# A change to a kernel

A Trainium2 kernel in raw Bass for eight cores. Each change is traced through the code before it is run; then its result is given, and at the end why.

## The inputs

The reference program's inputs, by name, type and shape, before any split over the cores:

~~~text
x: float32 [8, 256, 128]
ctx_1024: float32 [8, 256, 128]
g_xattn: float32 [4]
g_ffn: float32 [4]
L0_xattn_igate_kernel: float32 [384, 4]
L0_xattn_igate_bias: float32 [4]
L0_xattn_fgate_kernel: float32 [384, 4]
L0_xattn_fgate_bias: float32 [4]
L0_xattn_rms_scale: float32 [32]
L0_ffn_router_w: float32 [128, 8]
L0_ffn_w1: float32 [8, 128, 512]
L0_ffn_b1: float32 [8, 512]
L0_ffn_w2: float32 [8, 512, 128]
L0_ffn_b2: float32 [8, 128]
L0_ffn_gamma: float32 [8, 128]
L0_ffn_beta: float32 [8, 128]
L1_xattn_Wq: float32 [128, 128]
L1_xattn_Wk: float32 [128, 128]
L1_xattn_Wv: float32 [128, 128]
L1_ffn_router_w: float32 [32, 128]
L1_ffn_router_bias: float32 [32]
L1_ffn_gate_w: float32 [32, 128, 128]
L1_ffn_up_w: float32 [32, 128, 128]
L1_ffn_down_w: float32 [32, 128, 128]
L1_ffn_sgate_w: float32 [512, 128]
L1_ffn_sup_w: float32 [512, 128]
L1_ffn_sdown_w: float32 [128, 512]
L2_xattn_Wq: float32 [128, 128]
L2_xattn_Wkv: float32 [16, 128]
L2_xattn_Wc: float32 [128, 128]
L2_ffn_q_w: float32 [128, 128]
L2_ffn_q_b: float32 [128]
L2_ffn_k_w: float32 [128, 64]
L2_ffn_k_b: float32 [64]
L2_ffn_v_w: float32 [128, 64]
L2_ffn_v_b: float32 [64]
L2_ffn_o_w: float32 [128, 128]
L2_ffn_o_b: float32 [128]
L2_ffn_router_w: float32 [128, 8]
L2_ffn_router_b: float32 [8]
L2_ffn_w1: float32 [8, 128, 256]
L2_ffn_b1: float32 [8, 256]
L2_ffn_w2: float32 [8, 256, 128]
L2_ffn_b2: float32 [8, 128]
L3_xattn_Wq: float32 [128, 128]
L3_xattn_bq: float32 [128]
L3_xattn_Wk: float32 [128, 128]
L3_xattn_bk: float32 [128]
L3_xattn_Wv: float32 [128, 128]
L3_xattn_bv: float32 [128]
L3_ffn_gate_w: float32 [8, 128]
L3_ffn_lb_bias: float32 [8]
L3_ffn_w1: float32 [8, 128, 128]
L3_ffn_w2: float32 [8, 128, 128]
L3_ffn_cfc: float32 [128, 128]
L3_ffn_cproj: float32 [128, 128]
~~~

## The kernel

This version passes the check below. Parts that the changes do not touch are left out, as marked.

~~~python
from contextlib import ExitStack
import numpy as np
import concourse.bass as bass
from concourse import mybir
F32 = mybir.dt.float32
F16 = mybir.dt.float16
BF16 = mybir.dt.bfloat16
U32 = mybir.dt.uint32
ALU = mybir.AluOpType
ACT = mybir.ActivationFunctionType
X_AXIS = mybir.AxisListType.X
CORES = 8
P = 128
N, D = 256, 128
T = N // P
NHEAD = 16
BLK = 32
HG = P // BLK
GROUPS = NHEAD // HG
# ... lines 20 to 22 left out
SHIFT = 1024.0
G_SCALE = 1024.0
W_SCALE = 64.0
# ... lines 26 to 31 stand in the diff
class Steps:
    def __init__(self, sem):
        self.sem, self.n = sem, 0
    def inc(self, ins):
        ins.then_inc(self.sem, 1)
        self.n += 1
    def link(self, eng, ins):
        ins.then_inc(self.sem, 1)
        self.n += 1
# ... lines 41 to 54 stand in the diff
    st.link(dve, nc.vector.reciprocal(k.std[:, :], k.std[:, :]))
    for t in range(T):
        nc.vector.tensor_scalar(k.xn[:, t, :], k.x[:, t, :], k.mv[:, t, 0:1], k.std[:, t:t + 1],
                                ALU.subtract, ALU.mult).then_inc(k.ln_xn, 1)
    for p in prep:
        p.vector(dve)
def ln_std(nc, k, act, i):
    act.wait_ge(k.ln_var, i + 1)
    nc.scalar.activation(k.std[:, :], k.mv[:, :, 1], ACT.Sqrt, bias=k.ln_eps[:, 0:1]).then_inc(k.ln_std, 1)
def warm_up(nc, k, products, bank=5):
# ... lines 65 to 85 left out
class Loads:
# ... lines 87 to 105 left out
    def make_hi(self, nc, act, p, part=0, parts=1):
        _, _, n, at = self.pieces[p]
# ... lines 108 to 112 left out
        ins = nc.scalar.activation(piece, piece, ACT.Copy, scale=W_SCALE)
# ... lines 114 to 116 left out
        _, _, n, at = self.pieces[p]
        pool.wait_ge(self.s_hi, p + 1)
        for part in range(parts):
# ... lines 120 to 125 left out
    def sync(self, nc, sp, attentions):
# ... lines 127 to 145 left out
        sp.wait_ge(k.l0f_downs, 8)
        for name in ("l2f_dn", "l3f_dn"):
            self.whole(nc, sp, name, k.dn[name[:3]], d[name])
# ... lines 149 to 155 stand in the diff
    W3 = N + P
    SCALE = float(1.0 / np.sqrt(HD))
# ... lines 158 to 171 left out
    s_ctp, s_ctx, s_wkv, s_mask, s_g, s_a, s_abs, s_soft, s_top, s_em, s_ntop, s_tp, s_cols, s_v, s_st, s_lg, s_d, s_c, s_o, s_ss, s_rs = [
# ... lines 173 to 179 left out
    def tensor(pe):
# ... lines 181 to 206 left out
        def weigh(r):
            pe.wait_ge(s_c, r + 1)
            c = cT[r % 2]
            nc.tensor.matmul(out[:, 0, r, :], c[:, 0:P], Vm[:, 0, r, :], start=True, stop=True)
            nc.tensor.matmul(out[:, 1, r, :], c[:, P:N], Vm[:, 0, r, :], start=True, stop=False)
            nc.tensor.matmul(out[:, 1, r, :], c[:, N:W3], Vm[:, 1, r, :], start=False, stop=True).then_inc(s_o, 1)
        def turn(i, src):
            for t in range(T):
                at = NH * (2 * i + t)
                ins = nc.tensor.transpose(cols_psum[:, at:at + NH], src[:, t * P:(t + 1) * P], k.ident[0:NH, 0:NH])
            ins.then_inc(s_tp, 1)
# ... lines 218 to 240 left out
        st = k.act_steps
# ... lines 242 to 250 left out
        nc.scalar.activation(soft, e1, ACT.Ln, bias=1.0).then_inc(s_soft, 1)
# ... lines 252 to 277 left out
        st = k.dve_steps
# ... lines 279 to 315 left out
        at = k.attn[:, :, :].rearrange("p t (h e) -> p t h e", h=NH)
# ... lines 317 to 328 left out
class Feed:
    def __init__(self, nc, k, tag, ln, E, K, kind, router, bias=None, guard=None):
        self.nc, self.k, self.tag, self.ln, self.E, self.K, self.kind = nc, k, tag, ln, E, K, kind
        self.router, self.bias, self.guard = router, bias, guard
        self.s_xh, self.s_xl, self.s_logits, self.s_arg, self.s_exp, self.s_G = k.feed_sems
        self.at = ("l0f", "l1f", "l2f", "l3f").index(tag) + 1
        E, K = self.E, self.K
# ... lines 336 to 367 left out
        nc, st, E, K = self.nc, self.k.dve_steps, self.E, self.K
# ... lines 369 to 387 left out
        nc, k, st, E = self.nc, self.k, self.k.dve_steps, self.E
# ... lines 389 to 411 left out
        at = k.up_at[self.tag] + col
# ... lines 413 to 431 left out
    bank = lambda e, b: k.ps[:, b, 0:N]
# ... lines 433 to 469 left out
    def scalar(act):
        f.inputs_scalar(act, prep)
        f.exp_scalar(act)
        for e in range(E):
            if e >= R:
                act.wait_ge(s_dn, e - R + 1)
            for b in range(NF):
                i = e * NF + b
                act.wait_ge(s_up, i + 1)
                nc.scalar.activation(H[e % R][:, b, :], k.ps[:, b, 0:N], ACT.Gelu, bias=b1[:, i:i + 1],
                                     scale=1.0 / W_SCALE).then_inc(s_act, 1)
                if i % 2:
                    L.make_hi(nc, act, 4 + i // 8, i // 2 % 4, 4)
            if e == 2:
                act.wait_ge(s_gtp, 1)
                nc.scalar.activation(gT, k.ps[0:E, 6, 0:N], ACT.Copy).then_inc(s_gT, 1)
        nc.scalar.preload_act_table_set("sqrt_and_others")
# ... lines 487 to 504 left out
        st = k.dve_steps
# ... lines 506 to 546 left out
class Gated:
    LAGS = {"swiglu": (5, 4, 4), "gelu": (3, 2, 1), "relu2": (4, 4, 4)}
    def __init__(self, nc, k, tag, kind, gi, units, shared, feed, b1=None, b2=None, make=(), ln=None, src=None, done=None):
        self.done = done
# ... lines 551 to 558 left out
        self.at = ("l1f", "l2f", "l3f").index(tag) + 1
# ... lines 560 to 639 left out
        for bank, blocks in banks:
# ... lines 641 to 652 left out
    def scalar(self, act):
# ... lines 654 to 656 left out
        for s in self.steps():
            if s < U:
                bank, n = self.banks(s)[0][0], self.cols(s)
# ... lines 660 to 713 left out
        nc, k, st, E = self.nc, self.k, self.k.dve_steps, self.f.E
# ... lines 715 to 718 left out
        nc, k, f, st, U = self.nc, self.k, self.f, self.k.dve_steps, len(self.units)
# ... lines 720 to 749 left out
    def tensor(pe):
        ln_tensor(nc, k, pe, ln, prep)
        g.tensor(pe)
    def scalar(act):
        g.f.inputs_scalar(act, prep)
        g.scalar(act)
    def pool(pool):
        g.pool(pool)
    def vector(dve):
        ln_vector(nc, k, dve, ln, prep)
        g.f.pads_vector(dve)
        g.f.inputs_vector(dve)
        g.vector(dve)
# ... lines 763 to 765 left out
def values_copy(nc, k, a, bank):
    for t in range(T):
        ins = nc.scalar.activation(a.V[:, t, :, 0:a.dv], values_psum(k, a, bank, t), ACT.Copy)
    return ins
class ContextKeys:
    def __init__(self, nc, k, a, part, bank):
        self.nc, self.k, self.a, self.part, self.bank = nc, k, a, part, bank
        self.s_p, self.s_hi, self.s_packed = a.key_sems[:3]
        self.groups = [(g, k.ps[:, bank, c:c + N]) for g, c in ((2 * part, 0), (2 * part + 1, N))] if part < 2 else None
    def tensor(self, pe):
        nc, k, a = self.nc, self.k, self.a
        pe.wait_ge(k.loads.s[a.in_sem], 16)
        if self.groups:
            for g, out in self.groups:
                ins = nc.tensor.matmul(out, a.w["k"][:, g * P:(g + 1) * P], k.ctxT[:, :], start=True, stop=True)
        else:
            for t in range(T):
                out = k.ps[:, self.bank, t * P:(t + 1) * P]
                ins = nc.tensor.matmul(out, k.ctxT[:, t * P:(t + 1) * P], a.w["v"], start=True, stop=a.bias_v is None)
                if a.bias_v is not None:
                    ins = nc.tensor.matmul(out, k.ones[0:1, :], a.bias_v[0:1, :], start=False, stop=True)
        ins.then_inc(self.s_p, 1)
# ... lines 788 to 804 left out
    def vector(self, dve):
        nc, k, a = self.nc, self.k, self.a
        if not self.groups:
            return
        dve.wait_ge(self.s_hi, self.part + 1)
        if a.after is not None:
            dve.wait_ge(a.after.s_place, a.PLACED)
        for g, kk in self.groups:
            hi = k.hi[:, 4 + g % 2, :]
            if a.bias is None:
                ins = nc.vector.scalar_tensor_tensor(a.K[:, g, :], hi, a.sign_k, kk, ALU.mult, ALU.add)
            else:
                ins = nc.vector.scalar_tensor_tensor(a.K[:, g, :], kk, a.bias[:, 4 + g:5 + g], hi, ALU.add, ALU.add)
        ins.then_inc(self.s_packed, 1)
class ContextChoice:
# ... lines 820 to 823 left out
    def tensor(self, pe):
        nc, k, a = self.nc, self.k, self.a
        pe.wait_ge(k.loads.s[a.in_sem], 16)
        for t in range(T):
            nc.tensor.matmul(self.kv[:, t, :], k.ctxT[:, t * P:(t + 1) * P], a.w["kv"], start=True, stop=True)
        nc.tensor.matmul(k.ps[:, self.banks[0], 0:N], a.w["full"], k.ctxT[:, :], start=True, stop=True).then_inc(self.s_p, 1)
    def spread(self, part):
        return self.k.Kc[:, :, :].rearrange("p t (j r) -> p t j r", j=HG)[:, :, :, 2 + 8 * part:10 + 8 * part]
    def keys(self):
        return self.kv[:, :, 0:8].unsqueeze(2).to_broadcast([P, T, HG, 8])
    def scalar(self, act):
        nc, k = self.nc, self.k
        act.wait_ge(k.s_fill, 3)
        act.wait_ge(self.s_p, 1)
        for part in (0, 2):
            nc.scalar.activation(self.spread(part), self.keys(), ACT.Copy)
        nc.scalar.activation(k.Vc[:, :, 0, :], self.kv[:, :, 8:16], ACT.Copy).then_inc(self.s_hi, 1)
        nc.scalar.activation(k.choice[:, :], k.ps[:, self.banks[0], 0:N], ACT.Copy).then_inc(self.s_hi, 1)
    def vector(self, dve):
        nc, k = self.nc, self.k
        dve.wait_ge(self.s_hi, 1)
        nc.vector.tensor_tensor(self.spread(1), self.keys(), self.spread(0), ALU.subtract)
        nc.vector.tensor_tensor(k.Vc[:, :, 1, :], self.kv[:, :, 8:16], k.Vc[:, :, 0, :], ALU.subtract)
        for a in self.biased:
            dve.wait_ge(k.loads.s[a.in_sem], 16)
# ... lines 849 to 857 stand in the diff
        self.w, self.K, self.V, self.in_sem, self.keys, self.bias, self.bias_v = w, K, V, in_sem, keys, bias, bias_v
# ... lines 859 to 868 stand in the diff
            self.key_sems = [k.sem(f"{tag}_keys_{n}") for n in ("projected", "hi", "packed", "placed")]
            self.s_place = self.key_sems[3]
            self.s_places = [self.s_place] * GROUPS
        if self.own:
            self.s_places = {g: k.sem(f"{tag}_keys_placed{g}") for g in self.DMA_PLACES}
# ... lines 874 to 884 stand in the diff
        return slice(BLK * j, BLK * (j + 1))
    def place_keys(self, nc, sp):
        k = self.k
        sp.wait_ge(k.s_fill, 3)
        for g in self.DMA_PLACES if self.own else range(GROUPS):
            if self.own:
                sp.wait_ge(self.s_prep, self.b_prep + g + 1)
            else:
                sp.wait_ge(self.key_sems[2], g // 2 + 1)
            for j in range(HG):
# ... lines 895 to 900 stand in the diff
        return self.k.ps[:, (7, 5, 4, 7)[g], N:2 * N]
    def proj(self, pe, g):
# ... lines 903 to 984 stand in the diff
            self.score_context(pe)
        for g in range(2 if self.keys == "ctx" else 3):
            self.proj(pe, g)
        if self.mqa:
            self.choose(pe)
# ... lines 990 to 1030 stand in the diff
        if self.bias is not None and g == 0:
            act.wait_ge(self.s_sb, 1)
        if self.bias is None:
            ins = nc.scalar.activation(k.hi[:, g, :], self.q_psum(g), ACT.Copy)
        else:
            ins = nc.scalar.activation(k.hi[:, g, :], self.q_psum(g), ACT.Identity, bias=self.signed[:, g:g + 1], scale=self.sign_q)
        if self.own:
            if g >= 2:
# ... lines 1039 to 1074 stand in the diff
        if self.bias is None:
            ins = nc.vector.scalar_tensor_tensor(k.Qs[:, g, :], k.hi[:, g, :], self.sign_q, self.q_psum(g), ALU.mult, ALU.add)
        else:
            ins = nc.vector.scalar_tensor_tensor(k.Qs[:, g, :], self.q_psum(g), self.bias[:, g:g + 1], k.hi[:, g, :], ALU.add, ALU.add)
        if self.own:
            ins = nc.vector.scalar_tensor_tensor(self.K[:, g, :], self.k_psum(g), self.bias[:, 4 + g:5 + g],
# ... lines 1081 to 1147 stand in the diff
            k.sem(f"{tag}_{x}") for x in ("context_scores", "onehot", "onehot_tp", "onehot_T", "selected", "chosen")]
        as_f16 = lambda u: k.P32[:, u, 0:N].bitcast(F16)
        self.oh = as_f16(0).rearrange("p (t m) -> p t m", t=T)
# ... lines 1151 to 1186 left out
        nc, k, st = self.nc, self.k, self.k.dve_steps
# ... lines 1188 to 1202 left out
def attention_stage(nc, k, a, add, prep=(), pieces=(), after=None):
    def tensor(pe):
        ln_tensor(nc, k, pe, a.ln, prep, after)
        a.tensor(pe)
    def scalar(act):
        ln_scalar(nc, k, act, a.ln, prep)
        a.scalar(act)
    def pool(pool):
        if pieces:
# ... lines 1212 to 1282 stand in the diff
    def vector(dve):
        ln_vector(nc, k, dve, a.ln, prep)
        a.vector(dve)
        g.f.pads_vector(dve)
        dve.wait_ge(lat.s_out, 1)
        nc.vector.tensor_tensor(k.xl[:, :], k.xnT[:, :], k.xh[:, :], ALU.subtract).then_inc(g.f.s_xl, 1)
        g.vector(dve)
# ... lines 1290 to 1300 left out
    out, at = {}, 0
# ... lines 1302 to 1305 left out
def program(nc, d, out):
    with ExitStack() as ctx:
        k = Ctx()
        k.d = d
        def sb(name, shape, dt=F32):
            return ctx.enter_context(nc.sbuf_tensor(name, shape, dt))
        k.sem = lambda name: ctx.enter_context(nc.semaphore(name))
        k.x, k.xn, k.ctx, k.attn = [sb(n, [P, T, D]) for n in ("x", "xn", "ctx", "attn")]
        k.xnT, k.ctxT, k.attnT = [sb(n, [P, N]) for n in ("xnT", "ctxT", "attnT")]
        k.xh, k.xl = sb("x_hi", [P, N], F16), sb("x_lo", [P, N], F16)
        k.stats, k.mv, k.std = sb("stats", [P, T, 6]), sb("mv", [P, T, 2]), sb("std", [P, T])
        k.early = sb("early", [P, sum(EARLY.values())])
        k.consts, k.ones = sb("consts", [P, sum(CONSTS.values())]), sb("ones", [1, P])
        k.Qs, k.hi = sb("Qs", [P, GROUPS, N], F16), sb("hi", [P, GROUPS + 2, N], F16)
# ... lines 1320 to 1322 left out
        k.ident, k.g_all, k.gate_w, k.gate_b, k.rms_w, k.mask, k.head_row = [e[n] for n in (
            "ident", "gates", "gate_w", "gate_b", "rms", "mask", "head_row")]
        k.signs, k.shift_rows, k.iota = e["signs"], e["shift"], e["iota"]
        k.gating = sb("gating", [P, 33 * P], F16)
        k.one_hot, k.identh = k.gating[:, 0:32 * P], k.gating[:, 32 * P:33 * P]
# ... lines 1328 to 1334 left out
        k.up_at, k.dn, at = {}, {}, [0, 0]
# ... lines 1336 to 1338 left out
        at = [0, 0]
# ... lines 1340 to 1343 left out
        k.KZ, context_keys = sb("KZ", [P, GROUPS, HG, N], F16), sb("K", [P, GROUPS, N], F16)
        k.Qaug, k.NM = sb("Qaug", [P, 2, N], F16), sb("NM", [P, 2, T, P], F16)
        k.choice, k.Kc, k.Vc = sb("choice", [P, N]), sb("Kc", [P, T, P], F16), sb("Vc", [P, T, 2, 8], F16)
        V8, V1 = sb("V8", [P, T, NHEAD, BLK]), sb("V1", [P, T, 1, BLK])
        k.P32, k.PH, k.PL = sb("P32", [P, 4, 1024]), sb("PH", [P, 4, 1024], F16), sb("PL", [P, 4, 1024], F16)
        own_keys = k.PL[:, 2:3, :].rearrange("p a (g n) -> p (a g) n", g=GROUPS)
        k.shift_zeros = k.NM[:, :, :, :].rearrange("p r t n -> p (r t n)")
        k.PH_f32, k.PL_f32 = [b[:, :, :].rearrange("p a b -> p (a b)").bitcast(F32) for b in (k.PH, k.PL)]
# ... lines 1352 to 1355 left out
        k.misc, k.small, k.idx_i = sb("misc", [P, 480]), sb("small", [P, 128]), sb("idx_i", [P, T * 8], U32)
        k.cmask = k.Qaug[:, :, :].rearrange("p r n -> p (r n)").bitcast(BF16)[:, 0:N + P]
        k.identb, k.tanh_g, k.mhalf = sb("identb", [P, P], BF16), sb("tanh_g", [P, 8]), sb("minus_half", [P, 8])
        k.ln_eps = sb("ln_eps", [P, 1])
        k.ps = ctx.enter_context(nc.psum_tensor("ps", [P, 8, 512], F32))
        k.ln_var, k.ln_std, k.ln_xn, k.ln_tp, k.ln_T = [k.sem("ln_" + n) for n in ("var", "std", "xn", "tp", "T")]
        k.s_fill, k.s_tanh, k.s_eps = [k.sem(n) for n in ("fill", "tanh", "eps")]
        k.l0f_downs, k.s_done, k.s_stored = k.sem("l0f_down"), k.sem("x_done"), k.sem("stored")
        k.dve_steps, k.act_steps = Steps(k.sem("dve_steps")), Steps(k.sem("act_steps"))
# ... lines 1365 to 1378 stand in the diff
        feed = [Feed(nc, k, "l1f", 3, 32, 4, "softmax_all", w["l1x"]["router"], w["l1x"]["router_b"], (ALU.max, 1e-12)),
                Feed(nc, k, "l2f", None, 8, 2, "softmax_all", w["l2m"]["router"], w["l2m"]["router_b"], (ALU.add, 1e-8)),
                Feed(nc, k, "l3f", 7, 8, 2, "sigmoid", w["l3x"]["router"], w["l3x"]["router_b"], (ALU.add, 1e-6))]
        latent = Latent(nc, k, att[2], w["l2m"]["out"], w["l2m"]["out_b"])
        gated = [Gated(nc, k, "l1f", "swiglu", 3, pairs(0, 36), (0, 1), feed[0], ln=3,
                       make=list(zip((4, 6, 8, 10, 12, 13, 14, 15, 16), range(l1 + 4, len(k.loads.pieces))))),
                 Gated(nc, k, "l2f", "gelu", 5, [(e,) for e in range(8)], (), feed[1], b1=w["l2m"]["b1"],
# ... lines 1386 to 1392 stand in the diff
                  projected_attention_stage(nc, k, att[1], 4, w["l2x"]["out"], att[2], late[1:2]),
                  latent_stage(nc, k, latent, gated[1], late[2:3]), attention_stage(nc, k, att[3], 6), gated_stage(nc, k, 7, gated[2])]
        with nc.Block() as block:
            @block.sync
            def _(sp):
                k.loads.sync(nc, sp, att)
                for t in range(T):
                    sp.wait_ge(k.s_done, t + 1)
                    sp.dma_start(out[t * P:(t + 1) * P, :], k.x[:, t, :]).then_inc(k.s_stored, 16)
# ... lines 1402 to 1432 left out
def joined(spec, parts):
    a = np.zeros((P, sum(spec.values())), np.float32)
    at = 0
    for name, width in spec.items():
        part = parts[name]
# ... lines 1438 to 1440 left out
def layouts(i):
# ... lines 1442 to 1465 left out
    o["early"] = joined(EARLY, dict(
        ident=np.eye(P), gates=np.repeat(np.stack([f(i["g_xattn"]), f(i["g_ffn"])], 1).reshape(1, 8), P, 0),
# ... lines 1468 to 1476 left out
    for part in range(2):
# ... lines 1478 to 1497 left out
    o["l2m"] = joined(L2M, dict(
        q=blocks(half(i["L2_ffn_q_w"]), 4), k=blocks(i["L2_ffn_k_w"], 4), v=f(i["L2_ffn_v_w"]),
        bias=bias_cols(half(i["L2_ffn_q_b"]), i["L2_ffn_k_b"], 4), bias_v=f(i["L2_ffn_v_b"]).reshape(1, -1), out=f(i["L2_ffn_o_w"]),
        out_b=f(i["L2_ffn_o_b"]).reshape(P, 1), router=f(i["L2_ffn_router_w"]), router_b=spread(i["L2_ffn_router_b"]),
        b1=hidden_cols(i["L2_ffn_b1"]), b2=f(i["L2_ffn_b2"])))
    o["l3x"] = joined(L3X, dict(
        q=blocks(i["L3_xattn_Wq"], 8), k=blocks(i["L3_xattn_Wk"], 8), v=f(i["L3_xattn_Wv"]),
        bias=bias_cols(i["L3_xattn_bq"], i["L3_xattn_bk"], 8), bias_v=f(i["L3_xattn_bv"]).reshape(1, -1),
# ... lines 1506 to 1522 left out
~~~

## The check

Each version is built for the chip and then run in the instruction-level simulator with its race detector on. The run must end, and the outputs must be finite and agree with the reference within bounds. A version can fail by a data race, a semaphore race, a deadlock, NaN or inf, wrong values, a read of memory that it has not written, or a refusal by the build. The simulator fills memory that was never written with NaN and refuses most reads of bytes that still belong to an earlier tile. The race detector takes semaphore waits and drains, with what follows from them, as order. Queue order serves between TensorE's matmuls and transposes, except in the row-tile case below; on another engine it does not order a compute instruction's write after an earlier compute instruction's read, whatever the distance. It also counts as data races, when nothing orders them, two engines on one PSUM bank and 32-partition quadrant, reads included; two matmuls from different row tiles of one tiling mode into one bank and quadrant; and two Pool instructions in which different Q7 cores both read or both write the same 16 partitions, the cores being counted from each operand's start partition. A wait on an engine's compute instruction covers its earlier compute instructions. Most reads of SBUF or PSUM bytes last written under another tensor's name are refused, padding included.

## Change 1, to the kernel above

~~~diff
--- before.py
+++ after.py
@@ -26,6 +26,7 @@
 WARM = (0, 9, 10, 9, 8, 2, 9, 13)
 WARM_TURNED = (0, 3, 2, 3, 2, 2, 2, 3)
 WARM_OUT = (4, 1)
+SPLIT_LN = (3, 5, 7)
 WARM_UP = 8
 PIECE = 1024
 RING = 4
@@ -41,14 +42,22 @@
         eng.wait_ge(self.sem, self.n)
 class Ctx:
     pass
+def ln_stats(nc, k, dve, t):
+    st = k.dve_steps
+    st.link(dve, nc.vector.bn_stats(k.stats[:, t, :], k.x[:, t, :]))
+    st.link(dve, nc.vector.bn_aggr(k.mv[:, t, :], k.stats[:, t, :]))
 def ln_vector(nc, k, dve, i, prep=()):
     st = k.dve_steps
-    for t in range(T):
-        ins = nc.vector.bn_stats(k.stats[:, t, :], k.x[:, t, :])
-        st.inc(ins)
-    dve.wait_ge(st.sem, st.n)
-    for t in range(T):
-        ins = nc.vector.bn_aggr(k.mv[:, t, :], k.stats[:, t, :])
+    if i in SPLIT_LN:
+        st.link(dve, nc.vector.bn_stats(k.stats[:, 1, :], k.x[:, 1, :]))
+        ins = nc.vector.bn_aggr(k.mv[:, 1, :], k.stats[:, 1, :])
+    else:
+        for t in range(T):
+            ins = nc.vector.bn_stats(k.stats[:, t, :], k.x[:, t, :])
+            st.inc(ins)
+        dve.wait_ge(st.sem, st.n)
+        for t in range(T):
+            ins = nc.vector.bn_aggr(k.mv[:, t, :], k.stats[:, t, :])
     ins.then_inc(k.ln_var, 1)
     dve.wait_ge(k.ln_var, i + 1)
     dve.wait_ge(k.ln_std, i + 1)
@@ -149,7 +158,7 @@
         for p in range(self.first["l2f"], len(self.pieces)):
             self.piece(nc, sp, p)
         attentions[2].place_keys(nc, sp)
-        sp.wait_ge(attentions[2].done, 1)
+        sp.wait_ge(k.attention_sems[-1], T * 3)
         attentions[3].place_keys(nc, sp)
 def mlstm(nc, k, prep):
     NH, HD = 4, 32
@@ -849,9 +858,10 @@
             nc.vector.tensor_scalar(a.signed[:, 0:4], a.bias[:, 0:4], a.sign_q, None, ALU.mult)
             nc.vector.tensor_scalar(a.signed[:, 4:8], a.bias[:, 4:8], a.sign_k, k.shift_rows, ALU.mult, ALU.add).then_inc(a.s_sb, 1)
 class Attention:
-    DMA_PLACES = (1, 2)
+    DMA_PLACES = (1, 2, 3)
     PLACED = 16 * NHEAD
     UNITS = 2 * GROUPS
+    LAG = 2
     def __init__(self, nc, k, n, tag, ln, kd, dv, scale, w, K, V, in_sem, keys, bias=None, bias_v=None, done=None):
         self.done, self.after = done, None
         self.nc, self.k, self.n, self.tag, self.ln, self.kd, self.dv, self.scale = nc, k, n, tag, ln, kd, dv, scale
@@ -859,10 +869,11 @@
         self.own, self.mqa = keys == "own", keys == "chosen"
         self.sign_q, self.sign_k = [k.signs[:, c:c + 1] for c in ((0, 1) if kd == 8 else (2, 3))]
         (self.s_pj, self.s_hi, self.s_prep, self.s_mx, self.s_rd, self.s_nm, self.s_mt, self.s_qa, self.s_st, self.s_ex,
-         self.s_pv, self.s_ot, self.s_otp) = k.attention_sems
-        self.b_pj = self.b_hi = self.b_prep = self.b_nm = self.b_mt = self.b_qa = self.b_pv = self.b_ot = GROUPS * n
+         self.s_pv, self.s_ot, self.s_otp, self.s_at) = k.attention_sems
+        self.b_pj = self.b_hi = self.b_prep = self.b_nm = self.b_mt = self.b_qa = GROUPS * n
         self.b_mx = self.b_rd = NHEAD * n
-        self.b_st = self.b_ex = self.UNITS * n
+        self.b_st = self.b_ex = self.b_pv = self.UNITS * n
+        self.b_ot, self.b_otp, self.b_at = (T + 1) * n, T * n, T * n
         if bias is not None:
             self.s_sb, self.signed = k.sem(f"{tag}_signed_bias"), k.signed[:, 8 * (n % 2):8 * (n % 2) + 8]
         if keys == "ctx":
@@ -874,11 +885,10 @@
             self.s_v, self.s_vc = [k.sem(f"{tag}_values{x}") for x in ("", "_copied")]
         if self.mqa:
             self.select_sems()
-        self.OT = [k.ps[:, 6 + g % 2, 0:N] for g in range(GROUPS)]
-        self.OS = [k.PL_f32[:, g * N:(g + 1) * N] for g in range(GROUPS)]
-        self.O = k.ps[:, 2:4, :].rearrange("p t (h e) -> p t h e", h=NHEAD)
-        self.MT = [k.ps[:, b, N:N + P].bitcast(F16) for b in (6, 6, 7, 6)]
-        self.mx = k.small[:, 0:16].rearrange("p (r t j) -> p r t j", r=2, t=T)
+        self.OS = [k.PL_f32[:, t * 512:(t + 1) * 512] for t in range(T)]
+        self.O = [k.ps[:, b, :].rearrange("p (h e) -> p h e", h=NHEAD) for b in (6, 1)]
+        self.MT = k.ps[:, 2, 0:P].bitcast(F16)
+        self.mx = k.small[:, 0:16].rearrange("p (r h) -> p r h", r=2)
         self.rs = k.small[:, 16:16 + T * NHEAD].rearrange("p (t h) -> p t h", t=T)
         self.attn = k.attn[:, :, 0:NHEAD * dv].rearrange("p t (h e) -> p t h e", h=NHEAD)
     def head(self, j):
@@ -895,6 +905,9 @@
                 sp.dma_start(k.KZ[self.head(j), g, j, :], self.K[self.head(j), g, :]).then_inc(self.s_places[g], 16)
     def group_keys(self, g):
         return 0 if self.mqa else g
+    def out_psum(self, t, g):
+        bank = 6 if t == 0 else 7 if g < GROUPS - 1 else 0
+        return self.k.ps[:, bank, g * P:(g + 1) * P]
     def q_psum(self, g):
         return self.k.ps[:, (7, 5, 4, 7)[g], 0:N]
     def k_psum(self, g):
@@ -903,82 +916,79 @@
         nc, k = self.nc, self.k
         if g == 3:
             pe.wait_ge(self.s_prep, self.b_prep + 1)
-            if self.own:
-                pe.wait_ge(self.s_vc, 1)
         ins = nc.tensor.matmul(self.q_psum(g), self.w["q"][:, g * P:(g + 1) * P], k.xnT[:, :], start=True, stop=True)
         if self.own:
             ins = nc.tensor.matmul(self.k_psum(g), self.w["k"][:, g * P:(g + 1) * P], k.xnT[:, :], start=True, stop=True)
         ins.then_inc(self.s_pj, 1)
     def own_values(self, pe):
         nc, k, nv = self.nc, self.k, NHEAD * self.dv
-        pe.wait_ge(self.s_prep, self.b_prep + 1)
         for t in range(T):
-            out = k.ps[:, 7, t * P:t * P + nv]
+            out = k.ps[:, 6, t * P:t * P + nv]
             nc.tensor.matmul(out, k.xnT[:, t * P:(t + 1) * P], self.w["v"][:, 0:nv], start=True, stop=False)
             ins = nc.tensor.matmul(out, k.ones[0:1, :], self.bias_v[0:1, 0:nv], start=False, stop=True)
         ins.then_inc(self.s_v, 1)
-    def max_scores(self, pe, g, js):
-        nc, k = self.nc, self.k
-        pe.wait_ge(self.s_prep, self.b_prep + g + 1)
-        if self.keys == "ctx" and g == 0 and js[0] == 0:
-            pe.wait_ge(self.s_place, self.PLACED)
-        if self.own and g in self.DMA_PLACES and js[0] == 0:
-            pe.wait_ge(self.s_places[g], 16 * HG)
+    def max_scores(self, pe, i, js):
+        nc, k, t = self.nc, self.k, i // 2
         for j in js:
-            if 4 * g + j >= 2:
-                pe.wait_ge(self.s_rd, self.b_rd + 4 * g + j - 1)
-            for t in range(T):
-                ins = nc.tensor.matmul(k.ps[:, j % 2, t * N:(t + 1) * N], k.Qs[:, g, t * P:(t + 1) * P],
-                                       k.KZ[:, self.group_keys(g), j, :], start=True, stop=True)
+            if t == 0:
+                pe.wait_ge(self.s_prep, self.b_prep + 2 * (i % 2) + j // 2 + 1)
+            if 4 * i + j >= 2:
+                pe.wait_ge(self.s_rd, self.b_rd + 4 * i + j - 1)
+            g = 2 * (i % 2) + j // 2
+            if self.own and t == 0 and g in self.DMA_PLACES and j % 2 == 0:
+                pe.wait_ge(self.s_places[g], 16 * HG)
+            for x in range(2):
+                ins = nc.tensor.matmul(k.ps[:, j % 2, x * N:(x + 1) * N], k.Qs[:, g, t * P:(t + 1) * P],
+                                       k.KZ[:, self.group_keys(g), 2 * (j % 2) + x, :], start=True, stop=True)
             ins.then_inc(self.s_mx, 1)
-    def turn(self, pe, g):
-        nc, k = self.nc, self.k
-        pe.wait_ge(self.s_nm, self.b_nm + g + 1)
-        if g:
-            pe.wait_ge(self.s_qa, self.b_qa + g)
-        if g == 3:
-            pe.wait_ge(self.s_ot, self.b_ot + 1)
-        for t in range(T):
-            ins = nc.tensor.transpose(self.MT[g][:, t * P:(t + 1) * P], k.NM[:, g % 2, t, :], k.identh)
+    def turn(self, pe, i):
+        nc, k = self.nc, self.k
+        pe.wait_ge(self.s_nm, self.b_nm + i + 1)
+        if i:
+            pe.wait_ge(self.s_ex, self.b_ex + 2 * i - 1)
+        for c in range(2):
+            ins = nc.tensor.transpose(self.MT[:, c * P:(c + 1) * P], k.NM[:, i % 2, c, :], k.identh)
         ins.then_inc(self.s_mt, 1)
     def scores_T(self, pe, u):
-        nc, k, g, hc = self.nc, self.k, u // 2, u % 2
-        if hc == 0:
-            pe.wait_ge(self.s_qa, self.b_qa + g + 1)
-        if g:
+        nc, k, i, c = self.nc, self.k, u // 2, u % 2
+        g = self.group_keys(2 * (i % 2) + c)
+        if c == 0:
+            pe.wait_ge(self.s_qa, self.b_qa + i + 1)
+        if i:
             pe.wait_ge(self.s_ex, self.b_ex + u - 1)
-        elif hc == 1:
+        elif c == 1:
             pe.wait_ge(self.s_prep, self.b_prep + 3)
-        for jj in range(2):
-            keys = k.KZ[:, self.group_keys(g), 2 * hc + jj, :]
-            for t in range(T):
-                ins = nc.tensor.matmul(k.ps[:, 2 + 2 * hc + jj, t * N:(t + 1) * N], keys[:, t * P:(t + 1) * P],
-                                       k.Qaug[:, g % 2, :], start=True, stop=True)
-        ins.then_inc(self.s_st, 1)
-    def weigh(self, pe, g):
-        nc, k = self.nc, self.k
-        pe.wait_ge(self.s_ex, self.b_ex + 2 * g + 2)
-        if g >= 2:
-            pe.wait_ge(self.s_ot, self.b_ot + g - 1)
-        at = 2 * (g % 2)
-        probs = k.P32[:, at:at + 2, :].rearrange("p u (j s q) -> p (u j) s q", j=2, s=T)
         for s in range(T):
             for j in range(HG):
-                ins = nc.tensor.matmul(self.OT[g][self.head(j), :], self.V[:, s, 0 if self.mqa else HG * g + j, :], probs[:, j, s, :],
+                out = k.ps[:, 2 + 2 * c + j // 2, (2 * (j % 2) + s) * P:(2 * (j % 2) + s + 1) * P]
+                ins = nc.tensor.matmul(out, k.KZ[:, g, j, s * P:(s + 1) * P], k.Qaug[:, i % 2, c * P:(c + 1) * P], start=True, stop=True)
+        ins.then_inc(self.s_st, 1)
+    def weigh(self, pe, u):
+        nc, k, t, g = self.nc, self.k, u // 4, u % 4
+        if u == 0 and self.own:
+            pe.wait_ge(self.s_vc, 1)
+        pe.wait_ge(self.s_ex, self.b_ex + u + 1)
+        probs = k.P32[:, u % 4, :].rearrange("p (j s q) -> p j s q", j=HG, s=T)
+        for s in range(T):
+            for j in range(HG):
+                ins = nc.tensor.matmul(self.out_psum(t, g)[self.head(j), :], self.V[:, s, 0 if self.mqa else HG * g + j, :], probs[:, j, s, :],
                                        start=(s == 0), stop=(s == T - 1))
         ins.then_inc(self.s_pv, 1)
-    def turn_out(self, pe, g):
-        nc, k = self.nc, self.k
-        pe.wait_ge(self.s_ot, self.b_ot + g + 1)
-        for t in range(T):
-            ins = nc.tensor.transpose(k.ps[:, 2 + t, g * P:(g + 1) * P], self.OS[g][:, t * P:(t + 1) * P], k.ident)
-        if g == GROUPS - 1:
+    def turn_out(self, pe, t, groups):
+        nc, k = self.nc, self.k
+        bank = (6, 1)[t]
+        for g in groups:
+            pe.wait_ge(self.s_ot, self.b_ot + 1 + t + (t == 1 and g == GROUPS - 1))
+            ins = nc.tensor.transpose(k.ps[:, bank, g * P:(g + 1) * P], self.OS[t][:, g * P:(g + 1) * P], k.ident)
+        if groups[-1] == GROUPS - 1:
             ins.then_inc(self.s_otp, 1)
-    def tensor(self, pe):
+    def tensor(self, pe, between=None):
         nc, k = self.nc, self.k
         pe.wait_ge(self.k.loads.s[self.in_sem], 16)
         pe.wait_ge(self.k.loads.s["gating"], 16)
         pe.wait_ge(self.k.ln_T, self.ln + 1)
+        if self.keys == "ctx":
+            pe.wait_ge(self.s_place, self.PLACED)
         if self.own:
             pe.wait_ge(self.k.s_fill, 4)
         if self.mqa:
@@ -990,41 +1000,32 @@
         self.max_scores(pe, 0, (0, 1))
         if self.keys == "ctx":
             self.proj(pe, 2)
+        if self.own:
+            self.proj(pe, 3)
+            self.own_values(pe)
         self.max_scores(pe, 0, (2, 3))
-        if self.own:
-            self.own_values(pe)
-        else:
+        if not self.own:
             self.proj(pe, 3)
-            self.max_scores(pe, 1, (0, 1))
+        self.max_scores(pe, 1, (0, 1))
         for u in range(self.UNITS):
-            g, hc = u // 2, u % 2
-            if hc == 0:
-                self.turn(pe, g)
-                if (1 if self.own else 0) < g < GROUPS - 1:
-                    self.max_scores(pe, g + 1, (2,))
+            i, c = u // 2, u % 2
+            if c == 0:
+                self.turn(pe, i)
+                if 0 < i < GROUPS - 1:
+                    self.max_scores(pe, i + 1, (2,))
             self.scores_T(pe, u)
-            if self.own and u < 4:
-                if u == 1:
-                    self.max_scores(pe, 1, range(HG))
-                    self.proj(pe, 3)
-                if u == 2:
-                    self.max_scores(pe, 2, (0, 1))
-                if u == 3:
-                    self.max_scores(pe, 2, (2, 3))
-                    self.weigh(pe, 0)
-                    self.max_scores(pe, 3, (0, 1))
-                continue
-            if hc == 0 and g + 1 < GROUPS:
-                self.max_scores(pe, g + 1, (3,) if g else (2, 3))
-            if hc == 1 and g >= 1:
-                self.weigh(pe, g - 1)
-            if hc == 1 and g + 2 < GROUPS:
-                self.max_scores(pe, g + 2, (0, 1))
-        pe.wait_ge(self.s_ex, self.b_ex + self.UNITS - 1)
-        for g in range(GROUPS - 1):
-            self.turn_out(pe, g)
-        self.weigh(pe, GROUPS - 1)
-        self.turn_out(pe, GROUPS - 1)
+            if c == 0 and i + 1 < GROUPS:
+                self.max_scores(pe, i + 1, (3,) if i else (2, 3))
+            if u >= self.LAG:
+                self.weigh(pe, u - self.LAG)
+            if c == 1 and i + 2 < GROUPS:
+                self.max_scores(pe, i + 2, (0, 1))
+        self.turn_out(pe, 0, range(GROUPS))
+        self.weigh(pe, self.UNITS - 2)
+        if between is not None:
+            between(pe)
+        self.weigh(pe, self.UNITS - 1)
+        self.turn_out(pe, 1, range(GROUPS))
     def proj_hi(self, act, g):
         nc, k = self.nc, self.k
         act.wait_ge(self.s_pj, self.b_pj + g + 1)
@@ -1039,36 +1040,36 @@
                 act.wait_ge(self.s_prep, self.b_prep + g - 1)
             ins = nc.scalar.activation(k.hi[:, 4 + g % 2, :], self.k_psum(g), ACT.Identity, bias=self.signed[:, 4 + g:5 + g], scale=self.sign_k)
         ins.then_inc(self.s_hi, 1)
-    def scalar(self, act):
+    def scalar(self, act, between=None):
         nc, k = self.nc, self.k
         for g in range(2 if self.keys == "ctx" else 3):
             self.proj_hi(act, g)
         nc.scalar.preload_act_table_set("exp_and_others")
         if self.mqa:
             self.choice_scalar(act)
+        for g in range(2 if self.keys == "ctx" else 3, GROUPS):
+            self.proj_hi(act, g)
         if self.own:
             act.wait_ge(self.s_v, 1)
-            values_copy(nc, k, self, 7).then_inc(self.s_vc, 1)
-        for g in range(2 if self.keys == "ctx" else 3, GROUPS):
-            if not (self.own and g == 3):
-                self.proj_hi(act, g)
+            values_copy(nc, k, self, 6).then_inc(self.s_vc, 1)
         for u in range(self.UNITS):
             act.wait_ge(self.s_st, self.b_st + u + 1)
             if u >= 4:
-                act.wait_ge(self.s_pv, self.b_pv + u // 2 - 1)
-            hc = u % 2
-            s = k.ps[:, 2 + 2 * hc:4 + 2 * hc, :].rearrange("p a b -> p (a b)")
+                act.wait_ge(self.s_pv, self.b_pv + u - 3)
+            c = u % 2
+            s = k.ps[:, 2 + 2 * c:4 + 2 * c, :].rearrange("p a b -> p (a b)")
             nc.scalar.activation(k.P32[:, u % 4, :], s, ACT.Exp, scale=self.scale).then_inc(self.s_ex, 1)
-            if self.own and u == 1:
-                self.proj_hi(act, 3)
-            if u in (3, 5):
-                self.copy_out(act, u // 2 - 1)
-        self.copy_out(act, 2)
-        self.copy_out(act, 3)
+            if u == 5:
+                self.copy_out(act, 0, 0, GROUPS)
+        self.copy_out(act, 1, 0, GROUPS - 1)
+        if between is not None:
+            between(act)
+        self.copy_out(act, 1, GROUPS - 1, GROUPS)
         nc.scalar.preload_act_table_set("sqrt_and_others")
-    def copy_out(self, act, g):
-        act.wait_ge(self.s_pv, self.b_pv + g + 1)
-        self.nc.scalar.activation(self.OS[g], self.OT[g], ACT.Copy).then_inc(self.s_ot, 1)
+    def copy_out(self, act, t, a, b):
+        act.wait_ge(self.s_pv, self.b_pv + GROUPS * t + b)
+        bank = 6 if t == 0 else 7 if a == 0 else 0
+        self.nc.scalar.activation(self.OS[t][:, a * P:b * P], self.k.ps[:, bank, a * P:b * P], ACT.Copy).then_inc(self.s_ot, 1)
     def pack(self, dve, g):
         nc, k = self.nc, self.k
         dve.wait_ge(self.s_hi, self.b_hi + g + 1)
@@ -1081,67 +1082,69 @@
                                                  k.hi[:, 4 + g % 2, :], ALU.add, ALU.add)
             if g not in self.DMA_PLACES:
                 k.dve_steps.link(dve, ins)
-            for j in range(0 if g in self.DMA_PLACES else HG):
-                ins = nc.vector.tensor_copy(k.KZ[self.head(j), g, j, :], self.K[self.head(j), g, :])
+                for j in range(HG):
+                    ins = nc.vector.tensor_copy(k.KZ[self.head(j), g, j, :], self.K[self.head(j), g, :])
         if self.mqa and g == 0:
             for j in range(2, HG):
                 ins = nc.vector.tensor_copy(k.KZ[self.head(j), 0, j, :], self.chosen_keys[self.head(j), :])
         ins.then_inc(self.s_prep, 1)
-    def maxima(self, dve, g, js):
+    def maxima(self, dve, i, js):
         nc, k = self.nc, self.k
         for j in js:
-            dve.wait_ge(self.s_mx, self.b_mx + 4 * g + j + 1)
-            nc.vector.tensor_reduce(self.mx[:, g % 2, :, j], k.ps[:, j % 2, :].rearrange("p (t n) -> p t n", t=T), X_AXIS,
+            dve.wait_ge(self.s_mx, self.b_mx + 4 * i + j + 1)
+            nc.vector.tensor_reduce(self.mx[:, i % 2, 2 * j:2 * j + 2], k.ps[:, j % 2, :].rearrange("p (h n) -> p h n", h=2), X_AXIS,
                                     ALU.max).then_inc(self.s_rd, 1)
-    def shifts(self, dve, g):
+    def shifts(self, dve, i):
         nc, k, st = self.nc, self.k, self.k.dve_steps
-        dve.wait_ge(self.s_rd, self.b_rd + 4 * g + 4)
-        if g >= 2:
-            dve.wait_ge(self.s_mt, self.b_mt + g - 1)
-        nm = k.NM[:, g % 2, :, :].rearrange("p t (j r) -> p t j r", r=BLK)
-        full = k.small[:, 56:64].rearrange("p (t j) -> p t j", t=T)
-        for out in (full, nm[:, :, :, 0]):
-            ins = nc.vector.tensor_scalar(out, self.mx[:, g % 2, :, :], -1.0 / SHIFT, None, ALU.mult)
-        st.link(dve, ins)
-        nc.vector.tensor_tensor(nm[:, :, :, 1], full, nm[:, :, :, 0], ALU.subtract).then_inc(self.s_nm, 1)
-    def shift_q(self, dve, g):
-        nc, k = self.nc, self.k
-        dve.wait_ge(self.s_mt, self.b_mt + g + 1)
-        if g >= 2:
-            dve.wait_ge(self.s_st, self.b_st + 2 * g - 2)
-        nc.vector.tensor_tensor(k.Qaug[:, g % 2, :], self.MT[g], k.Qs[:, g, :], ALU.add).then_inc(self.s_qa, 1)
-    def vector(self, dve):
-        nc, k, st, dv = self.nc, self.k, self.k.dve_steps, self.dv
+        dve.wait_ge(self.s_rd, self.b_rd + 4 * i + 4)
+        if i >= 2:
+            dve.wait_ge(self.s_mt, self.b_mt + i - 1)
+        nm = k.NM[:, i % 2, :, :].rearrange("p g (j r) -> p (g j) r", r=BLK)
+        st.link(dve, nc.vector.tensor_scalar(nm[:, :, 0], self.mx[:, i % 2, :], -1.0 / SHIFT, None, ALU.mult))
+        nc.vector.scalar_tensor_tensor(nm[:, :, 1], self.mx[:, i % 2, :], -1.0 / SHIFT, nm[:, :, 0], ALU.mult,
+                                       ALU.subtract).then_inc(self.s_nm, 1)
+    def shift_q(self, dve, i):
+        nc, k, t = self.nc, self.k, i // 2
+        dve.wait_ge(self.s_mt, self.b_mt + i + 1)
+        if i >= 2:
+            dve.wait_ge(self.s_st, self.b_st + 2 * i - 2)
+        two = lambda v: v.rearrange("p (g q) -> p g q", g=2)
+        nc.vector.tensor_tensor(two(k.Qaug[:, i % 2, :]), two(self.MT), k.Qs[:, 2 * (i % 2):2 * (i % 2) + 2, t * P:(t + 1) * P],
+                                ALU.add).then_inc(self.s_qa, 1)
+    def finish(self, dve, t):
+        nc, st, dv = self.nc, self.k.dve_steps, self.dv
+        dve.wait_ge(self.s_otp, self.b_otp + t + 1)
+        st.link(dve, nc.vector.reciprocal(self.rs[:, t, :], self.O[t][:, :, dv]))
+        nc.vector.tensor_tensor(self.attn[:, t], self.O[t][:, :, 0:dv], self.rs[:, t, :].unsqueeze(2).to_broadcast([P, NHEAD, dv]),
+                                ALU.mult).then_inc(self.s_at, 1)
+        dve.wait_ge(self.s_at, self.b_at + t + 1)
+    def vector(self, dve, between=None):
         if self.mqa:
             self.choice_vector(dve)
         self.pack(dve, 0)
+        self.pack(dve, 1)
         if self.own:
-            self.maxima(dve, 0, (0, 1))
-        self.pack(dve, 1)
-        self.maxima(dve, 0, range(2 if self.own else 0, HG))
-        for g in range(GROUPS):
-            self.shifts(dve, g)
-            if g == 0:
+            self.pack(dve, 2)
+        self.maxima(dve, 0, (0, 1))
+        if self.own:
+            self.pack(dve, 3)
+        self.maxima(dve, 0, (2, 3))
+        for i in range(GROUPS):
+            self.shifts(dve, i)
+            if i == 0 and not self.own:
                 self.pack(dve, 2)
-            elif g + 1 < GROUPS and not (g == 1 and self.own):
-                self.maxima(dve, g + 1, (0,))
-            self.shift_q(dve, g)
-            if g == 0:
-                if not self.own:
-                    self.pack(dve, 3)
+            elif i + 1 < GROUPS:
+                self.maxima(dve, i + 1, (0,))
+            self.shift_q(dve, i)
+            if i == 0 and not self.own:
+                self.pack(dve, 3)
                 self.maxima(dve, 1, range(HG))
-            elif g == 1 and self.own:
-                self.pack(dve, 3)
-                self.maxima(dve, 2, range(HG))
-            elif g + 1 < GROUPS:
-                self.maxima(dve, g + 1, range(1, HG))
-        dve.wait_ge(self.s_otp, self.n + 1)
-        st.link(dve, nc.vector.reciprocal(self.rs, self.O[:, :, :, dv]))
-        ins = nc.vector.tensor_tensor(self.attn, self.O[:, :, :, 0:dv], self.rs.unsqueeze(3).to_broadcast([P, T, NHEAD, dv]), ALU.mult)
-        if self.done is not None:
-            ins.then_inc(self.done, 1)
-        else:
-            st.link(dve, ins)
+            elif i + 1 < GROUPS:
+                self.maxima(dve, i + 1, range(1, HG))
+        self.finish(dve, 0)
+        if between is not None:
+            between(dve)
+        self.finish(dve, 1)
     def select_sems(self):
         k, tag = self.k, self.tag
         self.s_score, self.s_oh, self.s_ohtp, self.s_ohT, self.s_sel, self.s_chosen = [
@@ -1212,71 +1215,84 @@
             pool.wait_ge(a.s_nm, a.b_nm + 1)
         for p in pieces:
             k.loads.make_lo(nc, pool, p, 4)
+    def add_tile(dve, t):
+        k.dve_steps.link(dve, nc.vector.scalar_tensor_tensor(k.x[:, t, :], k.attn[:, t, :], k.tanh_g[:, add:add + 1], k.x[:, t, :],
+                                                             ALU.mult, ALU.add))
     def vector(dve):
         ln_vector(nc, k, dve, a.ln, prep)
-        a.vector(dve)
-        k.dve_steps.link(dve, nc.vector.scalar_tensor_tensor(k.x[:, :, :], k.attn[:, :, :], k.tanh_g[:, add:add + 1], k.x[:, :, :],
-                                                             ALU.mult, ALU.add))
+        def between(dve):
+            add_tile(dve, 0)
+            ln_stats(nc, k, dve, 0)
+        a.vector(dve, between)
+        add_tile(dve, 1)
     return dict(tensor=tensor, scalar=scalar, gpsimd=pool, vector=vector)
 def projected_attention_stage(nc, k, a, add, w_out, later, prep=()):
-    s_at = a.done
     s_tp, s_T, s_o = [k.sem(f"{a.tag}_{n}") for n in ("attn_tp", "attn_T", "projected")]
+    turned, out = [k.ps[:, b, 0:P] for b in (6, 7)], [k.ps[:, b, 0:P] for b in (3, 4)]
+    def turn(pe, t):
+        pe.wait_ge(a.s_at, a.b_at + t + 1)
+        nc.tensor.transpose(turned[t], k.attn[:, t, :], k.ident).then_inc(s_tp, 1)
+    def project(pe, t):
+        pe.wait_ge(s_T, t + 1)
+        nc.tensor.matmul(out[t], k.attnT[:, t * P:(t + 1) * P], w_out, start=True, stop=True).then_inc(s_o, 1)
+    def copy(act, t):
+        act.wait_ge(s_tp, t + 1)
+        nc.scalar.activation(k.attnT[:, t * P:(t + 1) * P], turned[t], ACT.Copy).then_inc(s_T, 1)
     def tensor(pe):
         ln_tensor(nc, k, pe, a.ln, prep)
-        a.tensor(pe)
+        a.tensor(pe, lambda pe: turn(pe, 0))
+        project(pe, 0)
         warm_up(nc, k, WARM_OUT[0])
-        pe.wait_ge(s_at, 1)
-        for t in range(T):
-            ins = nc.tensor.transpose(k.ps[:, 0, t * P:(t + 1) * P], k.attn[:, t, :], k.ident)
-        ins.then_inc(s_tp, 1)
+        turn(pe, 1)
         warm_up(nc, k, WARM_OUT[1])
-        pe.wait_ge(s_T, 1)
-        for t in range(T):
-            ins = nc.tensor.matmul(k.ps[:, 1, t * P:(t + 1) * P], k.attnT[:, t * P:(t + 1) * P], w_out, start=True, stop=True)
-        ins.then_inc(s_o, 1)
+        project(pe, 1)
     def scalar(act):
         ln_scalar(nc, k, act, a.ln, prep)
-        a.scalar(act)
-        act.wait_ge(s_tp, 1)
-        nc.scalar.activation(k.attnT[:, :], k.ps[:, 0, 0:N], ACT.Copy).then_inc(s_T, 1)
+        a.scalar(act, lambda act: copy(act, 0))
+        copy(act, 1)
     def pool(pool):
         nc.gpsimd.memset(later.V[:, :, :, later.dv:later.dv + 1], 1.0)
         nc.gpsimd.memset(later.V[:, :, :, later.dv + 1:BLK], 0.0).then_inc(k.s_fill, 1)
     def vector(dve):
         ln_vector(nc, k, dve, a.ln, prep)
         a.vector(dve)
-        dve.wait_ge(s_o, 1)
-        k.dve_steps.link(dve, nc.vector.scalar_tensor_tensor(k.x[:, :, :], k.ps[:, 1, 0:N].rearrange("p (t d) -> p t d", t=T),
-                                                             k.tanh_g[:, add:add + 1], k.x[:, :, :], ALU.mult, ALU.add))
+        for t in range(T):
+            dve.wait_ge(s_o, t + 1)
+            k.dve_steps.link(dve, nc.vector.scalar_tensor_tensor(k.x[:, t, :], out[t], k.tanh_g[:, add:add + 1], k.x[:, t, :],
+                                                                 ALU.mult, ALU.add))
+            if t == 0:
+                ln_stats(nc, k, dve, 0)
     return dict(tensor=tensor, scalar=scalar, gpsimd=pool, vector=vector)
 class Latent:
     def __init__(self, nc, k, a, w_out, b_out):
         self.nc, self.k, self.a, self.w_out, self.b_out = nc, k, a, w_out, b_out
-        self.s_at = a.done
         self.s_tp, self.s_T, self.s_o, self.s_out = [k.sem(f"{a.tag}_{n}") for n in ("attn_tp", "attn_T", "projected", "tokens_T")]
         self.rows = NHEAD * a.dv
 def latent_stage(nc, k, lat, g, prep=()):
     a, rows = lat.a, lat.rows
+    turned = [k.ps[0:rows, b, 0:P] for b in (6, 7)]
+    def turn(pe, t):
+        pe.wait_ge(a.s_at, a.b_at + t + 1)
+        nc.tensor.transpose(turned[t], k.attn[:, t, 0:rows], k.ident).then_inc(lat.s_tp, 1)
+    def copy(act, t):
+        act.wait_ge(lat.s_tp, t + 1)
+        nc.scalar.activation(k.attnT[0:rows, t * P:(t + 1) * P], turned[t], ACT.Copy).then_inc(lat.s_T, 1)
     def tensor(pe):
         ln_tensor(nc, k, pe, a.ln, prep)
-        a.tensor(pe)
+        a.tensor(pe, lambda pe: turn(pe, 0))
         warm_up(nc, k, WARM_OUT[0])
-        pe.wait_ge(lat.s_at, 1)
-        for t in range(T):
-            ins = nc.tensor.transpose(k.ps[0:rows, 0, t * P:(t + 1) * P], k.attn[:, t, 0:rows], k.ident)
-        ins.then_inc(lat.s_tp, 1)
+        turn(pe, 1)
         warm_up(nc, k, WARM_OUT[1])
-        pe.wait_ge(lat.s_T, 1)
-        nc.tensor.matmul(k.ps[:, 1, 0:N], lat.w_out[0:rows, :], k.attnT[0:rows, :], start=True, stop=True).then_inc(lat.s_o, 1)
+        pe.wait_ge(lat.s_T, T)
+        nc.tensor.matmul(k.ps[:, 3, 0:N], lat.w_out[0:rows, :], k.attnT[0:rows, :], start=True, stop=True).then_inc(lat.s_o, 1)
         g.tensor(pe)
     def scalar(act):
         ln_scalar(nc, k, act, a.ln, prep)
-        a.scalar(act)
-        act.wait_ge(lat.s_tp, 1)
-        nc.scalar.activation(k.attnT[0:rows, :], k.ps[0:rows, 0, 0:N], ACT.Copy).then_inc(lat.s_T, 1)
+        a.scalar(act, lambda act: copy(act, 0))
+        copy(act, 1)
         act.wait_ge(lat.s_o, 1)
-        nc.scalar.activation(k.xh[:, :], k.ps[:, 1, 0:N], ACT.Identity, bias=lat.b_out).then_inc(g.f.s_xh, 1)
-        nc.scalar.activation(k.xnT[:, :], k.ps[:, 1, 0:N], ACT.Identity, bias=lat.b_out).then_inc(lat.s_out, 1)
+        nc.scalar.activation(k.xh[:, :], k.ps[:, 3, 0:N], ACT.Identity, bias=lat.b_out).then_inc(g.f.s_xh, 1)
+        nc.scalar.activation(k.xnT[:, :], k.ps[:, 3, 0:N], ACT.Identity, bias=lat.b_out).then_inc(lat.s_out, 1)
         g.scalar(act)
     def pool(pool):
         g.pool(pool)
@@ -1365,14 +1381,14 @@
         k.feed_sems = [k.sem("feed_" + n) for n in ("x_hi", "x_lo", "logits", "exp_arg", "exp", "gates")]
         k.gated_sems = [k.sem("gated_" + n) for n in ("gate_parts", "gates_tp", "gates_T")]
         k.attention_sems = [k.sem("att_" + n) for n in ("proj", "proj_hi", "packed", "max_scores", "maxima", "shifts", "turned",
-                                                        "q_shifted", "scores_T", "probs", "weighed", "out_copied", "out_turned")]
+                                                        "q_shifted", "scores_T", "probs", "weighed", "out_copied", "out_turned", "attn")]
         k.loads = Loads(nc, k)
         pairs = lambda a, b: [(e, e + 1) for e in range(a, b, 2)]
         l1, l2, l3 = [k.loads.first[t] for t in ("l1f", "l2f", "l3f")]
         att = [Attention(nc, k, 0, "l1x", 2, 8, 8, float(1 / np.sqrt(8.0)), w["l1x"], context_keys, V8, "l1x", "ctx"),
-               Attention(nc, k, 1, "l2x", 4, 8, 8, float(1 / np.sqrt(8.0)), w["l2x"], None, V1, "l2x", "chosen", done=k.sem("l2x_attn")),
+               Attention(nc, k, 1, "l2x", 4, 8, 8, float(1 / np.sqrt(8.0)), w["l2x"], None, V1, "l2x", "chosen"),
                Attention(nc, k, 2, "l2m", 5, 4, 4, 0.5, w["l2m"], own_keys, V4, "l2m", "own", bias=w["l2m"]["bias"],
-                         bias_v=w["l2m"]["bias_v"], done=k.sem("l2m_attn")),
+                         bias_v=w["l2m"]["bias_v"]),
                Attention(nc, k, 3, "l3x", 6, 8, 8, float(1 / np.sqrt(128.0)), w["l3x"], context_keys, V8, "l3x", "ctx", bias=w["l3x"]["bias"],
                          bias_v=w["l3x"]["bias_v"])]
         att[3].after = att[0]
@@ -1386,7 +1402,7 @@
                        b2=w["l2m"]["b2"][0:8, :], src=latent),
                  Gated(nc, k, "l3f", "relu2", 7, [(0,)] + pairs(1, 9), (0,), feed[2], ln=7, done=k.s_done)]
         early = [ContextKeys(nc, k, att[0], part, (1, 2, 0)[part]) for part in range(3)]
-        late = [ContextKeys(nc, k, att[3], part, (1, 1, 0)[part]) for part in range(3)]
+        late = [ContextKeys(nc, k, att[3], part, (3, 1, 0)[part]) for part in range(3)]
         stages = [mlstm(nc, k, early[0]), normed_experts(nc, k, 1, early[1:]),
                   attention_stage(nc, k, att[0], 2, [ContextChoice(nc, k, att[1], att[2:], (0, 1))], (6, 7), k.l0f_var),
                   gated_stage(nc, k, 3, gated[0], late[0:1]),
~~~

### Trace

1. The diff, in order.
 - `SPLIT_LN`, `ln_stats`, `ln_vector`: for norms 3, 5 and 7, tile 0 statistics (`stats`, `mv`) move into the preceding stage.
 - `Loads.sync`: waits on the shared `att_attn` semaphore at 6.
 - `Attention.__init__`: `DMA_PLACES` gains 3; there are new bases; `OS` goes per tile; `O` is banks 6 and 1; `MT` is bank 2; `mx` is reshaped.
 - `out_psum`: banks 6, 7, 0.
 - PE part: own values in bank 6, and `max_scores`, `turn`, `scores_T`, `weigh`, `turn_out`, `tensor` reordered by query tile.
 - ACT part: order, `copy_out`, `between`.
 - DVE part: `pack`, `maxima`, `shifts`, `shift_q`, `finish`, `vector`.
 - Stages: attention adds per tile; projected uses banks 6/7 and 3/4; latent uses 6/7 and 3.
 - Program: one new shared semaphore, two `done` semaphores gone, `late[0]` in bank 3.

2. Norm split. Do stages 3, 5 and 7 each get tile 0 exactly once? Norm 3 follows `attention_stage(att[0])`, norm 5 follows the projected stage, and norm 7 follows `attention_stage(att[3])`. Each calls `ln_stats(..., 0)` after a linked update of `x[:, 0, :]`. Stats and aggregate are both linked. `ln_var` still gets one increment, on tile 1's aggregate, and ACT's wait on it also covers tile 0's earlier aggregate. The previous readers of `mv` are ACT, covered by the `ln_std` wait, and DVE, covered by many later waits.

3. Semaphore bases. Per attention: `s_pv` 8 (`b_pv` = 8n), `s_ot` 3 (`(T+1)*n`), `s_otp` 2, `s_at` 2, `s_mx` and `s_rd` 16, `s_nm`, `s_mt` and `s_qa` 4. After three attentions `s_at` is 6 = `T * 3`, and only DVE increments it. The total number of semaphores is unchanged: two `done` ones are replaced by `attn` and `placed3`.

4. Data layout. For u: i=u//2, c=u%2, tile u//4, group u%4. `max_scores` item j handles group 2(i%2)+j//2 and heads 2(j%2)+x, so the local head is 4(j//2)+2(j%2)+x = 2j+x. This matches `mx[..., 2j:2j+2]` and the merged `(g j)` view of `NM` (stride 32, 4·32=128). Score columns: bank j//2, offset (2(j%2)+s)·128, so flat j·256+s·128+q, which is what `weigh` reads as `(j s q)`. `shifts` writes hi = fp16(−m/1024), then −m/1024 − hi, after a link. `shift_q` adds `MT` as (c,q) to `Qs` groups 2(i%2)+c at tile t; only `MT` is in PSUM. `turn_out` gives columns g·128+32j+e, as `O[t]` expects.

5. Non-own order, as a deadlock test. PE: max(0,0..3), proj 3, then max(1,0) needs `s_prep` 3 and `s_rd` 3. DVE does pack 0, pack 1, maxima(0), shifts(0), pack 2, so prep 3 arrives without PE. PE turn(0) lets shift_q(0) run, then pack 3. max(1,2) needs prep 4 and rd 5, which DVE supplies in maxima(1). At u=2: turn(1), then max(2,2) needs rd 9, that is maxima(2,0); DVE does it between shifts(1) and shift_q(1), and its input was issued at u=1. At u=4 the same holds with rd 13. At u=6 no maxima remain. It proceeds.

6. Own order. PE: proj 0..2, max(0,0..1) on prep 1, proj 3, values, then max(0,2) needs prep 2, rd 1 and `s_places[1]` ≥ 64. DVE packs 0, 1, 2 before maxima(0,0). SP places group 1 on prep 2. pack 3 needs `s_hi` 4, from ACT after proj 3, whose `hi` slot wait (prep 2) is met. max(1,0) needs `s_places[2]`, and max(1,2) at u=0 needs `s_places[3]`; SP issues both on prep 3 and 4. `scores_T(3)` at u=3 comes later, so every key block is placed before it is read. `finish` at tile 1 precedes SP's placement for `att[3]`.

7. Probabilities and outputs. Exp(u) for u ≥ 4 waits `s_pv` ≥ u−3, that is weigh(u−4), so slot u%4 is free. ACT copies tile 0 after exp(5) on `s_pv` 4; PE issued weigh(3) at u=5. `turn_out(0)` waits `s_ot` 1. Tail: weigh(6) makes `s_pv` 7, ACT copies groups 0..2; PE `turn(0)` waits `s_at` 1 from finish(0), which needs only `s_otp` 1; ACT `copy(0)` waits `s_tp` 1; weigh(7) gives 8; the last copy gives `s_ot` 3; `turn_out(1)` waits 2, then 3. No cycle.

8. Bank 2. Can `turn(i)` write `MT` while Exp(2i−2) reads banks 2–3? `s_ex ≥ b_ex + 2i − 1` covers that Exp. `scores_T(2i)` waits `s_qa` i+1, so DVE has read `MT`. Banks 4–5 at u=1 wait prep 3, so projections 1 and 2 are consumed.

9. Banks 6, 7, 0, 1. Own values in 6: ACT's copy completes before weigh(0) through `s_vc`, and the prior user `turned[0]` was read before `project(0)`. Bank 7 at weigh(4): pack 3 finished, since max(1,2) waited prep 4. Bank 0 at weigh(7) and bank 1 at `turn_out(1)`: scores_T(6) waited `s_qa` 4, behind all maxima. ACT reads 7 while PE writes 0; then ACT reads 0 while PE writes 1. `turn_out(0)` overwrites bank 6 only after `s_ot`. The `start` flags in one quadrant belong to one open group at a time, so the bits are not cleared under a partial sum.

10. Same-engine reuse on DVE. maxima(i+1) overwrites `mx` read by shifts(i−1). Is there a wait? shift_q(i−1) waited `s_mt` i, which follows `s_nm` i, attached to that last read. `NM` reuse waits `s_mt` i−1; `Qaug` reuse waits `s_st` 2i−2, covering both units of i−2. `OS` spans `PL` rows 0–1, the same 1024 fp32 as before, clear of `own_keys` in row 2.

11. Stage banks. Outputs 3 and 4 follow Exp 6 and 7, waited in weigh(6) and weigh(7); warm-up bank 5 likewise. DVE finish(1) reads bank 1 when the next stage's prep starts; `late[0]` now uses bank 3, which avoids it. `late[2]` in bank 0 follows the `s_ot` 3 wait.

12. Could the gated stages write bank 3 while `late[0]`, or the latent `xnT` copy, still reads it? Their bank choice and first waits are left out. Nothing printed shows a conflict, though the question remains unsettled.

13. Weighing: no printed access is left unordered, and counts and layouts agree. The riskiest new access is the transposes into bank 2, closed by `pe.wait_ge(self.s_ex, self.b_ex + 2 * i - 1)` with the `s_qa` wait. The remaining doubt is bank 3 against the unseen gated code, which would be a data race. The forecast is a pass.

Verdict before the run: it passes the check (chance of passing: 77 in 100).

### Result

The version passed the check. It also gave the right result on a Trainium2 chip.

## Why change 1 passed

A near version failed with a data race:

~~~text
PsumBankConflict: PSUM bank conflict (core 0): DVE READ(ps) and the earlier PE WRITE(ps) both use PSUM bank 1, partitions 0-31, and nothing orders them: the earlier instruction is PE instruction #443 and engine DVE is only synchronized with PE instructions through #441.
Prior Instruction I-754 :  PE Matmult out=[dt.float32@ps_set+768:[[4096, 128], [1, 256]]] in=[dt.float32@ctxT_set:[[256, 128], [1, 256]], dt.float32@w_l3x_set+640:[[1304, 128], [1, 128]]] start_tensor_calc=True stop_tensor_calc=True tile_size=(128, 128) tile_position=(0, 0)  update:S[l3x_keys_projected]++1
[cut]
~~~

From that version to this one:

~~~diff
--- before.py
+++ after.py
@@ -1403,5 +1403,5 @@
                  Gated(nc, k, "l3f", "relu2", 7, [(0,)] + pairs(1, 9), (0,), feed[2], ln=7, done=k.s_done)]
         early = [ContextKeys(nc, k, att[0], part, (1, 2, 0)[part]) for part in range(3)]
-        late = [ContextKeys(nc, k, att[3], part, (1, 1, 0)[part]) for part in range(3)]
+        late = [ContextKeys(nc, k, att[3], part, (3, 1, 0)[part]) for part in range(3)]
         stages = [mlstm(nc, k, early[0]), normed_experts(nc, k, 1, early[1:]),
                   attention_stage(nc, k, att[0], 2, [ContextChoice(nc, k, att[1], att[2:], (0, 1))], (6, 7), k.l0f_var),
~~~

The place most likely to break is PSUM bank 1 where the first attention ends. The change moves the turned output of tile 1 there: `self.O = [... for b in (6, 1)]`, filled by `turn_out(1)` and read by DVE in `finish(dve, 1)`. The next stage's preparation is `late[0]`. In its printed PE code it waits only for the loaded weights, so nothing printed holds its two matmuls until DVE has finished that read.

The near version kept `late[0]` in bank 1. Its message names the second matmul, PE #443. `ps_set+768` is bank 1, column 256; `w_l3x_set+640` and the increment of `l3x_keys_projected` fit key group 1. DVE is synchronized only through #441, likely the last output transpose, which `s_otp` covers. The DVE instruction is cut from the message; it is likely one of the two reads in `finish`.

The deciding rule is the checker's, and the PSUM skill page agrees: two engines on one bank and quadrant need an order, reads included. `(3, 1, 0)[part]` keeps it. Bank 3 was last read by Exp 6, and `weigh(6)` waited for that before the preparation was issued. `late[0]` stood in bank 1 in the passing kernel too; there `O` lay in banks 2 and 3.

The trace in hindsight. The forecast was right. Step 11 decided it: "`late[0]` now uses bank 3, which avoids it" names the very collision of the near version, and its count for Exp 6 supplies the order for bank 3. Step 13 ranks the bank 2 transposes as the riskiest access, while the near run shows the bank 1 hand-over was the one that broke. Step 12 rests on the left-out gated code. The pass settles that doubt for the simulator, and the chip run gave right results as well.

To carry over. When an attention's final output moves to another PSUM bank, list what the next stage's preparation writes before its first wait on the reading engine, and check that it uses a different bank or waits for that read.
